# Mixture-of-experts dense phase: the rounded high half of the second hidden chunk is produced on ScalarE instead of VectorE, and the `hi1` semaphore is rewired

A Trainium2 kernel in raw Bass, reviewed for correctness before it was run.

## The reference

~~~python
import numpy as np
import jax
import jax.numpy as jnp
def _softmax(x, axis=-1):
    return jax.nn.softmax(x, axis=axis)
def _gelu(x):
    return jax.nn.gelu(x, approximate=True)
def _silu(x):
    return jax.nn.silu(x)
def _sigmoid(x):
    return jax.nn.sigmoid(x)
def _layernorm(x, axis=-1, eps=1e-05):
    m = jnp.mean(x, axis=axis, keepdims=True)
    v = jnp.var(x, axis=axis, keepdims=True)
    return (x - m) / jnp.sqrt(v + eps)
def _scatter_add(tgt, idx, src, axis=0):
    return tgt.at[idx].add(src)
def _segment_sum(src, seg, n):
    return jax.ops.segment_sum(src, seg, n)
kernel_name = 'mk_seq_postln_d2_jaxref_r8_61a16f'
def setup_inputs(seed: int=0):
    np.random.seed(seed)
    _w = jnp.asarray
    def _L0_attn_setup():
        import jax, jax.numpy as jnp
        import numpy as np
        CHUNK = 32
        NUM_HEADS = 4
        HEAD_K = 32
        HEAD_V = 32
        EPS = 1e-05
        def l2norm(x, eps=1e-06):
            return x * jax.lax.rsqrt(jnp.sum(x * x, axis=-1, keepdims=True) + eps)
        def causal_depthwise_conv(x, w):
            K = w.shape[1]
            l = x.shape[1]
            xp = jnp.pad(x, ((0, 0), (K - 1, 0), (0, 0)))
            return sum((w[:, k] * xp[:, k:k + l, :] for k in range(K)))
        def delta_rule_chunkwise(q, k, v, beta):
            b, h, l, dk = q.shape
            dv = v.shape[-1]
            c = CHUNK
            n = l // c
            q = l2norm(q)
            k = l2norm(k)
            v = v * beta[..., None]
            k_beta = k * beta[..., None]
            resh = lambda x: x.reshape(b, h, n, c, x.shape[-1])
            q, k, v, k_beta = map(resh, (q, k, v, k_beta))
            tri_strict = jnp.tril(jnp.ones((c, c), dtype=q.dtype), -1)
            attn = -(k_beta @ jnp.swapaxes(k, -1, -2)) * tri_strict
            def body(i, a):
                row = a[..., i, :]
                upd = jnp.einsum('bhnj,bhnjk->bhnk', row, a)
                return a.at[..., i, :].add(upd)
            attn = jax.lax.fori_loop(1, c, body, attn)
            attn = attn + jnp.eye(c, dtype=attn.dtype)
            u = attn @ v
            w = attn @ k_beta
            mask_causal = jnp.tril(jnp.ones((c, c), dtype=q.dtype), 0)
            S0 = jnp.zeros((b, h, dk, dv), dtype=q.dtype)
            to_front = lambda x: jnp.moveaxis(x, 2, 0)
            def step(S, inp):
                q_i, k_i, u_i, w_i = inp
                attn_i = q_i @ jnp.swapaxes(k_i, -1, -2) * mask_causal
                u_new = u_i - w_i @ S
                o_i = q_i @ S + attn_i @ u_new
                S = S + jnp.swapaxes(k_i, -1, -2) @ u_new
                return (S, o_i)
            S, o = jax.lax.scan(step, S0, (to_front(q), to_front(k), to_front(u), to_front(w)))
            o = jnp.moveaxis(o, 0, 2).reshape(b, h, l, dv)
            return (o, S)
        key = jax.random.key(seed)
        ks = jax.random.split(key, 12)
        b, l, d = (4, 512, 128)
        sc = 0.02
        return {'hidden_states': jax.random.normal(ks[0], (b, l, d), jnp.float32), 'Wq': jax.random.normal(ks[1], (128, 128), jnp.float32) * sc, 'Wk': jax.random.normal(ks[2], (128, 128), jnp.float32) * sc, 'Wv': jax.random.normal(ks[3], (128, 128), jnp.float32) * sc, 'conv_q': jax.random.normal(ks[4], (128, 4), jnp.float32) * 0.1, 'conv_k': jax.random.normal(ks[5], (128, 4), jnp.float32) * 0.1, 'conv_v': jax.random.normal(ks[6], (128, 4), jnp.float32) * 0.1, 'Wb': jax.random.normal(ks[7], (4, 128), jnp.float32) * sc, 'Wmix': jax.random.normal(ks[8], (4, 128), jnp.float32) * sc, 'norm_w': jnp.ones((32,), jnp.float32), 'Wo': jax.random.normal(ks[9], (128, 128), jnp.float32) * sc}
    _L0_attn_in = _L0_attn_setup()
    def _L0_ffn_setup():
        import jax, jax.numpy as jnp
        import numpy as np
        B, S, H, E, K = (4, 256, 128, 8, 2)
        key = jax.random.key(seed)
        k0, k1, k2, k3 = jax.random.split(key, 4)
        x = jax.random.normal(k0, (B, S, H), dtype=jnp.float32)
        router_w = jax.random.normal(k1, (E, H), dtype=jnp.float32) * np.float32(1.0 / np.sqrt(H))
        xav1 = np.float32(np.sqrt(2.0 / (2 * H + H)))
        w1 = jax.random.normal(k2, (E, 2 * H, H), dtype=jnp.float32) * xav1
        w2 = jax.random.normal(k3, (E, H, 2 * H), dtype=jnp.float32) * xav1
        return {'x': x, 'router_w': router_w, 'w1': w1, 'w2': w2}
    _L0_ffn_in = _L0_ffn_setup()
    def _L1_attn_setup():
        import math
        import jax, jax.numpy as jnp
        import numpy as np
        C = 8.0
        _MIN_RAD, _MAX_RAD = (0.9, 0.999)
        def block_diag_linear(x, w):
            B, T, D = x.shape
            H, bs, _ = w.shape
            xh = x.reshape(B, T, H, bs)
            return jnp.einsum('bthd,hde->bthe', xh, w).reshape(B, T, D)
        def linear_scan(a, b):
            def op(l, r):
                a1, b1 = l
                a2, b2 = r
                return (a1 * a2, a2 * b1 + b2)
            return jax.lax.associative_scan(op, (a, b), axis=1)[1]
        def _reference_tuple_inner(x, a_param, w_in, w_a):
            gate_x = jax.nn.sigmoid(block_diag_linear(x, w_in))
            gate_a = jax.nn.sigmoid(block_diag_linear(x, w_a))
            log_a = -C * jax.nn.softplus(a_param) * gate_a
            a = jnp.exp(log_a)
            multiplier = jnp.sqrt(1.0 - jnp.exp(2.0 * log_a))
            b = multiplier * (gate_x * x)
            y = linear_scan(a, b)
            h_last = y[:, -1, :]
            return (y, h_last)
        key = jax.random.key(seed)
        k1, k2, k3, k4 = jax.random.split(key, 4)
        B, T, D, H = (4, 512, 128, 8)
        bs = D // H
        x = jax.random.normal(k1, (B, T, D), dtype=jnp.float32)
        std = 1.0 / math.sqrt(bs)
        w_in = jax.random.normal(k2, (H, bs, bs), dtype=jnp.float32) * std
        w_a = jax.random.normal(k3, (H, bs, bs), dtype=jnp.float32) * std
        sp = jax.random.uniform(k4, (D,), dtype=jnp.float32, minval=-math.log(_MAX_RAD) / C, maxval=-math.log(_MIN_RAD) / C)
        a_param = jnp.log(jnp.exp(sp) - 1.0 + 1e-08)
        return {'x': x, 'a_param': a_param, 'w_in': w_in, 'w_a': w_a}
    _L1_attn_in = _L1_attn_setup()
    def _L1_ffn_setup():
        import jax, jax.numpy as jnp
        import numpy as np
        D_IN, D_HID = (128, 512)
        def _ternary(key, shape):
            return jax.random.randint(key, shape, -1, 2).astype(jnp.float32)
        def _tlin(x, w, s):
            return jnp.einsum('bsi,oi->bso', x, w) * s
        key = jax.random.key(seed)
        ks = jax.random.split(key, 12)
        inv = lambda fan: 1.0 / np.sqrt(fan).astype(np.float32)
        return {'x': jax.random.normal(ks[0], (4, 256, D_IN), dtype=jnp.float32), 'w1_w': _ternary(ks[1], (D_HID, D_IN)), 'w1_s': jax.random.uniform(ks[2], (D_HID,), dtype=jnp.float32) * inv(D_IN), 'w2_w': _ternary(ks[3], (D_HID, D_IN)), 'w2_s': jax.random.uniform(ks[4], (D_HID,), dtype=jnp.float32) * inv(D_IN), 'h1_w': _ternary(ks[5], (D_HID, D_HID)), 'h1_s': jax.random.uniform(ks[6], (D_HID,), dtype=jnp.float32) * inv(D_HID), 'h2_w': _ternary(ks[7], (D_HID, D_HID)), 'h2_s': jax.random.uniform(ks[8], (D_HID,), dtype=jnp.float32) * inv(D_HID), 'w3_w': _ternary(ks[9], (D_IN, D_HID)), 'w3_s': jax.random.uniform(ks[10], (D_IN,), dtype=jnp.float32) * inv(D_HID)}
    _L1_ffn_in = _L1_ffn_setup()
    _d = {'L0_attn_hidden_states': _L0_attn_in['hidden_states'], 'L0_attn_Wq': _L0_attn_in['Wq'], 'L0_attn_Wk': _L0_attn_in['Wk'], 'L0_attn_Wv': _L0_attn_in['Wv'], 'L0_attn_conv_q': _L0_attn_in['conv_q'], 'L0_attn_conv_k': _L0_attn_in['conv_k'], 'L0_attn_conv_v': _L0_attn_in['conv_v'], 'L0_attn_Wb': _L0_attn_in['Wb'], 'L0_attn_Wmix': _L0_attn_in['Wmix'], 'L0_attn_norm_w': _L0_attn_in['norm_w'], 'L0_attn_Wo': _L0_attn_in['Wo'], 'L0_ffn_router_w': _L0_ffn_in['router_w'], 'L0_ffn_w1': _L0_ffn_in['w1'], 'L0_ffn_w2': _L0_ffn_in['w2'], 'L1_attn_a_param': _L1_attn_in['a_param'], 'L1_attn_w_in': _L1_attn_in['w_in'], 'L1_attn_w_a': _L1_attn_in['w_a'], 'L1_ffn_w1_w': _L1_ffn_in['w1_w'], 'L1_ffn_w1_s': _L1_ffn_in['w1_s'], 'L1_ffn_w2_w': _L1_ffn_in['w2_w'], 'L1_ffn_w2_s': _L1_ffn_in['w2_s'], 'L1_ffn_h1_w': _L1_ffn_in['h1_w'], 'L1_ffn_h1_s': _L1_ffn_in['h1_s'], 'L1_ffn_h2_w': _L1_ffn_in['h2_w'], 'L1_ffn_h2_s': _L1_ffn_in['h2_s'], 'L1_ffn_w3_w': _L1_ffn_in['w3_w'], 'L1_ffn_w3_s': _L1_ffn_in['w3_s']}
    _x0 = _d['L0_attn_hidden_states']
    _d['L0_attn_hidden_states'] = jax.random.normal(jax.random.fold_in(jax.random.key(seed), 1), (4, 1024, 128), dtype=_x0.dtype)
    del _x0
    return _d
def reference(L0_attn_hidden_states, L0_attn_Wq, L0_attn_Wk, L0_attn_Wv, L0_attn_conv_q, L0_attn_conv_k, L0_attn_conv_v, L0_attn_Wb, L0_attn_Wmix, L0_attn_norm_w, L0_attn_Wo, L0_ffn_router_w, L0_ffn_w1, L0_ffn_w2, L1_attn_a_param, L1_attn_w_in, L1_attn_w_a, L1_ffn_w1_w, L1_ffn_w1_s, L1_ffn_w2_w, L1_ffn_w2_s, L1_ffn_h1_w, L1_ffn_h1_s, L1_ffn_h2_w, L1_ffn_h2_s, L1_ffn_w3_w, L1_ffn_w3_s):
    def _L0_attn_ref(hidden_states, Wq, Wk, Wv, conv_q, conv_k, conv_v, Wb, Wmix, norm_w, Wo):
        import jax, jax.numpy as jnp
        import numpy as np
        CHUNK = 32
        NUM_HEADS = 4
        HEAD_K = 32
        HEAD_V = 32
        EPS = 1e-05
        def l2norm(x, eps=1e-06):
            return x * jax.lax.rsqrt(jnp.sum(x * x, axis=-1, keepdims=True) + eps)
        def causal_depthwise_conv(x, w):
            K = w.shape[1]
            l = x.shape[1]
            xp = jnp.pad(x, ((0, 0), (K - 1, 0), (0, 0)))
            return sum((w[:, k] * xp[:, k:k + l, :] for k in range(K)))
        def delta_rule_chunkwise(q, k, v, beta):
            b, h, l, dk = q.shape
            dv = v.shape[-1]
            c = CHUNK
            n = l // c
            q = l2norm(q)
            k = l2norm(k)
            v = v * beta[..., None]
            k_beta = k * beta[..., None]
            resh = lambda x: x.reshape(b, h, n, c, x.shape[-1])
            q, k, v, k_beta = map(resh, (q, k, v, k_beta))
            tri_strict = jnp.tril(jnp.ones((c, c), dtype=q.dtype), -1)
            attn = -(k_beta @ jnp.swapaxes(k, -1, -2)) * tri_strict
            def body(i, a):
                row = a[..., i, :]
                upd = jnp.einsum('bhnj,bhnjk->bhnk', row, a)
                return a.at[..., i, :].add(upd)
            attn = jax.lax.fori_loop(1, c, body, attn)
            attn = attn + jnp.eye(c, dtype=attn.dtype)
            u = attn @ v
            w = attn @ k_beta
            mask_causal = jnp.tril(jnp.ones((c, c), dtype=q.dtype), 0)
            S0 = jnp.zeros((b, h, dk, dv), dtype=q.dtype)
            to_front = lambda x: jnp.moveaxis(x, 2, 0)
            def step(S, inp):
                q_i, k_i, u_i, w_i = inp
                attn_i = q_i @ jnp.swapaxes(k_i, -1, -2) * mask_causal
                u_new = u_i - w_i @ S
                o_i = q_i @ S + attn_i @ u_new
                S = S + jnp.swapaxes(k_i, -1, -2) @ u_new
                return (S, o_i)
            S, o = jax.lax.scan(step, S0, (to_front(q), to_front(k), to_front(u), to_front(w)))
            o = jnp.moveaxis(o, 0, 2).reshape(b, h, l, dv)
            return (o, S)
        x = hidden_states
        b, l, d = x.shape
        h, dk, dv = (NUM_HEADS, HEAD_K, HEAD_V)
        q = jax.nn.silu(causal_depthwise_conv(x @ Wq.T, conv_q))
        k = jax.nn.silu(causal_depthwise_conv(x @ Wk.T, conv_k))
        v = jax.nn.silu(causal_depthwise_conv(x @ Wv.T, conv_v))
        v_token = v.reshape(b, l, h, dv)
        qh = q.reshape(b, l, h, dk).transpose(0, 2, 1, 3)
        kh = k.reshape(b, l, h, dk).transpose(0, 2, 1, 3)
        vh = v_token.transpose(0, 2, 1, 3)
        beta = jax.nn.sigmoid(x @ Wb.T).transpose(0, 2, 1)
        o, S = delta_rule_chunkwise(qh, kh, vh, beta)
        o = o.transpose(0, 2, 1, 3)
        mix = jax.nn.sigmoid(x @ Wmix.T)[..., None]
        o = mix * o + (1.0 - mix) * v_token
        o = o * jax.lax.rsqrt(jnp.mean(o * o, axis=-1, keepdims=True) + EPS) * norm_w
        o = o.reshape(b, l, h * dv) @ Wo.T
        return o
    def _L0_ffn_ref(x, router_w, w1, w2):
        import jax, jax.numpy as jnp
        import numpy as np
        B, S, H, E, K = (4, 256, 128, 8, 2)
        bsz, seq, hidden = x.shape
        n_experts = w1.shape[0]
        tokens = x.reshape(-1, hidden)
        T = tokens.shape[0]
        logits = tokens @ router_w.T
        topv, topi = jax.lax.top_k(logits, K)
        w = jax.nn.softmax(topv, axis=-1).astype(tokens.dtype)
        gate = jnp.zeros((T, n_experts), tokens.dtype).at[jnp.arange(T)[:, None], topi].add(w)
        out = jnp.zeros_like(tokens)
        for e in range(n_experts):
            h = jax.nn.gelu(tokens @ w1[e].T, approximate=False)
            y = h @ w2[e].T
            out = out + gate[:, e:e + 1] * y
        return out.reshape(bsz, seq, hidden)
    def _L1_attn_ref(x, a_param, w_in, w_a):
        import math
        import jax, jax.numpy as jnp
        import numpy as np
        C = 8.0
        _MIN_RAD, _MAX_RAD = (0.9, 0.999)
        def block_diag_linear(x, w):
            B, T, D = x.shape
            H, bs, _ = w.shape
            xh = x.reshape(B, T, H, bs)
            return jnp.einsum('bthd,hde->bthe', xh, w).reshape(B, T, D)
        def linear_scan(a, b):
            def op(l, r):
                a1, b1 = l
                a2, b2 = r
                return (a1 * a2, a2 * b1 + b2)
            return jax.lax.associative_scan(op, (a, b), axis=1)[1]
        def _reference_tuple_inner(x, a_param, w_in, w_a):
            gate_x = jax.nn.sigmoid(block_diag_linear(x, w_in))
            gate_a = jax.nn.sigmoid(block_diag_linear(x, w_a))
            log_a = -C * jax.nn.softplus(a_param) * gate_a
            a = jnp.exp(log_a)
            multiplier = jnp.sqrt(1.0 - jnp.exp(2.0 * log_a))
            b = multiplier * (gate_x * x)
            y = linear_scan(a, b)
            h_last = y[:, -1, :]
            return (y, h_last)
        return _reference_tuple_inner(x, a_param, w_in, w_a)[0]
    def _L1_ffn_ref(x, w1_w, w1_s, w2_w, w2_s, h1_w, h1_s, h2_w, h2_s, w3_w, w3_s):
        import jax, jax.numpy as jnp
        import numpy as np
        D_IN, D_HID = (128, 512)
        def _ternary(key, shape):
            return jax.random.randint(key, shape, -1, 2).astype(jnp.float32)
        def _tlin(x, w, s):
            return jnp.einsum('bsi,oi->bso', x, w) * s
        h = jax.nn.silu(_tlin(x, w1_w, w1_s)) * _tlin(x, w2_w, w2_s)
        h = jax.nn.gelu(_tlin(h, h1_w, h1_s), approximate=False)
        h = jax.nn.gelu(_tlin(h, h2_w, h2_s), approximate=False)
        return _tlin(h, w3_w, w3_s)
    x = L0_attn_hidden_states
    x = _layernorm(x + _L0_attn_ref(x, L0_attn_Wq, L0_attn_Wk, L0_attn_Wv, L0_attn_conv_q, L0_attn_conv_k, L0_attn_conv_v, L0_attn_Wb, L0_attn_Wmix, L0_attn_norm_w, L0_attn_Wo), axis=-1)
    x = _layernorm(x + _L0_ffn_ref(x, L0_ffn_router_w, L0_ffn_w1, L0_ffn_w2), axis=-1)
    x = _layernorm(x + _L1_attn_ref(x, L1_attn_a_param, L1_attn_w_in, L1_attn_w_a), axis=-1)
    x = _layernorm(x + _L1_ffn_ref(x, L1_ffn_w1_w, L1_ffn_w1_s, L1_ffn_w2_w, L1_ffn_w2_s, L1_ffn_h1_w, L1_ffn_h1_s, L1_ffn_h2_w, L1_ffn_h2_s, L1_ffn_w3_w, L1_ffn_w3_s), axis=-1)
    return x
_drawn_inputs = setup_inputs
def setup_inputs(seed=0):
    import zlib
    import numpy as np
    out = dict(_drawn_inputs(seed))
    spreads = {'L0_attn_norm_w': (1.0, 0.2)}
    factors = {'L1_ffn_w1_w': 8.0,
     'L1_ffn_w1_s': 8.0,
     'L1_ffn_w2_w': 8.0,
     'L1_ffn_w2_s': 8.0,
     'L1_ffn_h1_w': 8.0,
     'L1_ffn_h1_s': 8.0,
     'L1_ffn_h2_w': 8.0,
     'L1_ffn_h2_s': 8.0,
     'L1_ffn_w3_w': 8.0,
     'L1_ffn_w3_s': 8.0}
    for name, (base, spread) in spreads.items():
        noise = np.random.default_rng([zlib.crc32(name.encode()), seed]).standard_normal(out[name].shape)
        drawn = base * np.exp(spread * noise) if base else spread * noise
        out[name] = jnp.asarray(drawn.astype(out[name].dtype))
    for name, factor in factors.items():
        out[name] = (out[name] * factor).astype(out[name].dtype)
    return out
~~~

## The kernel before

This version passed the check below.

Parts that the change does not touch are left out, as marked.

~~~python
from contextlib import ExitStack
import numpy as np
import concourse.bass as bass
import concourse.mybir as mybir
from concourse.alu_op_type import AluOpType as ALU
F32 = mybir.dt.float32
F32R = mybir.dt.float32r
U32 = mybir.dt.uint32
ACT = mybir.ActivationFunctionType
AX = mybir.AxisListType
B, L, D = 4, 1024, 128
NH, DK, C = 4, 32, 32
TOK = 128
NT = L // TOK
W = B * TOK
CN = TOK // C
CT = B * CN
NC = NT * CT
TAPS = 4
HALO = TAPS - 1
E, HID = 8, 256
HC = HID // 128
FF = 512
FC = FF // 128
LN_EPS, RMS_EPS, L2_EPS = 1e-5, 1e-5, 1e-6
WF = 2 * FF + 2 * FC * FF + FC * 128
WM = 2 * E * HID
PIECE = 512
NPIECE = (WM + WF) // PIECE
PIECES = ((0, 1), (2, 3), (4, 5), (6, 7, 8), (9, 10, 11), (12,), (13, 14, 15), (16, 17, 18))
PIECE_BUF = tuple(p % 2 for p in range(NPIECE))
LEAD = 5
SP_STEPS = 26
SK, SQ, SV, SATT, SKT, SVT = range(6)
NPACK = 6
C_ID, C_MEAN, C_HEAD, C_CAUSAL, C_EYE, C_SEL = 0, 128, 256, 384, 416, 448
N_CONST = C_SEL + E
V_S1, V_S2, V_HS1, V_HS2, V_S3, V_NORM, V_AP = 0, 4, 8, 12, 16, 17, 18
V_EPS, V_L2E, N_VEC = 19, 20, 21
def build(nc, io):
    ctx = ExitStack()
    with ctx:
# ... lines 43 to 54 left out
        def ps(name):
            return ctx.enter_context(nc.psum_tensor(name, [128, 512], F32))
        def sem(name):
            return ctx.enter_context(nc.semaphore(name))
# ... lines 59 to 129 left out
        kq = [[a1[:, :], a2[:, :]], [over(n, [128, W], F32, at_fb + 12288 + 2048 * i)[:, :] for i, n in enumerate(("k1", "q1"))]]
        squ = [[a3[:, :], a4[:, :]], [hf[:, 0, :], hf[:, 1, :]]]
        btanh = [a5[:, :], yg[:, 0, :]]
        btran = [oT[:, :], yg[:, 1, :]]
# ... lines 134 to 137 left out
        O_UP, O_DN = 0, E * HID
        NM = WM // PIECE
# ... lines 140 to 147 left out
        CENTRED = tuple(range((WM - O_DN) // PIECE)) + (NM,)
# ... lines 149 to 155 left out
        names = """w_in cst_in conv_in x_in pk_half pk_stored pk_loaded tb_in fw_in ws_in0 ws_in1 ws_hi ws_lo xs_in tt_stored
            ws_sum ws_mean ws_cen s3_row s3_read cen_ready w3_scaled wo_sum wo_mean wo_cen
            wtap_f wtap_hi wtap_done xt_hi xt_ready
            beta_proj qkv_proj qkv_act sq_done ss_done rs_ln rs_act kq_done kt_done vt_done kexp_done kexp_dve gram_done
            bt_ready beta_tmp beta_tok_done gram_read
            inv_in tinit t_mul t_step t_turned t_ready s_zero sp_step
            texp_ready m2_done wu_ready m4_done qp_step os_done s_ready o_copied
            mixl_done mix_act mix_o o_ready osq_done oss_done ors_done og_done wo_done x1_hi
            r_done lg_ready tk1 tk2 tk3 tk4 tk5 th_done tk6 tk7 gate_ready gtp_done gt_hi gt_ready
            gbp_done gb_ready up_done gelu_done hi1 lo0 lo1 dn_done yg_ready acc_ready
            lru_proj lru_t lru_a lru_m lru_l lru_mult lru_gx lru_b lru_scan hst_ready x3_hi x3_ready
            g_done u_done g_act glu_f glu_hi fa_ready h1_done h1_act h1_hi fb_ready h2_done h2_act h2_hi f2_ready f2_last
            w3_done out_stored""".split()
        S = {n: sem(n) for n in names}
        for n in "1234":
            for k in ("d", "sq", "var", "rs", "x"):
                S[k + n] = sem(f"ln{n}_{k}")
        S["y3"], S["mu3"] = sem("ln3_y"), sem("ln3_mu")
        START = """m2_done wu_ready qp_step os_done s_ready o_copied x1 d2
            dn_done lo0 lo1 gelu_done yg_ready acc_ready gb_ready w3_done gt_ready rs3 d3 lg_ready mix_act
            hst_ready out_stored fa_ready h1_done h2_done fb_ready x4 o_ready rs4 d4 x3_ready
            g_act glu_f""".split()
        CREDIT = {n: 1 for n in START}
        def after(name, n):
            return S[name], n + CREDIT.get(name, 0)
        block = ctx.enter_context(nc.Block())
        V, A, P, G = nc.vector, nc.scalar, nc.tensor, nc.gpsimd
        def rep(ap, axis, n):
            shape = list(ap.shape)
            shape[axis] = n
            return ap.broadcast_to(shape)
        def heads(n):
            return rep(cst[:, C_HEAD:C_HEAD + 128].rearrange("p (o h c) -> p o h c", o=1, h=NH), 1, n)
        def f32(ap):
            return ap.bitcast(F32)
        def by_seq(ap):
            return ap.rearrange("p (b n) -> p b n", b=B)
        LN_EXP, LN, SILU = "natural_log_exp_and_others", "natural_log", "silu_and_others"
# ... lines 194 to 349 left out
        def _(pe):
# ... lines 351 to 357 left out
                return ap.rearrange("p h c -> p (h c)")
            def beta(t):
                pe.wait_ge(S["xs_in"], 16 * t + 16)
                if t < LEAD:
                    need(pe, "bt_ready", t)
                elif t != LEAD + 1:
                    need(pe, "gram_read", 2 * t)
                    if t == NT - 1:
                        pe.wait_ge(*after("gb_ready", E))
                mm(by_seq(bank[beta_bank(t)][:, :]), wsm[:, 0, :], xs[:, :, HALO:HALO + TOK]).then_inc(S["beta_proj"], 1)
            def project(t, m):
                pe.wait_ge(S["xt_ready"], t + 1)
                if t < LEAD:
                    need(pe, "qkv_act", 3 * (t - 1) + m + 1)
                elif m < 2:
                    need(pe, "rs_ln", 2 * (t - 1) + m + 1)
                    if t == NT - 1:
                        pe.wait_ge(*after("gelu_done", 3 * E))
                elif t != LEAD + 1:
                    need(pe, "gram_read", 2 * (t - 1) + 1)
                    if t == NT - 1:
                        pe.wait_ge(*after("yg_ready", E))
                o = project_bank(t, m)
                xh, xl = xsh[x_slot(t)], xsl[x_slot(t)]
                for k in range(TAPS):
                    i = mm3(by_seq(bank[o][:, :]), wtaph[:, m, k, :], wtapl[:, m, k, :],
                            xh[:, :, k:k + TOK], xl[:, :, k:k + TOK], start=k == 0, stop=k == TAPS - 1)
                i.then_inc(S["qkv_proj"], 1)
            def squares(t):
                for m in range(2):
                    pe.wait_ge(S["sq_done"], 2 * t + m + 1)
                    need(pe, "rs_ln", 2 * (t - 1) + m + 1)
                    mm(bank[4 + m][:, :], head_w, squ[slot(t)][m]).then_inc(S["ss_done"], 1)
            def gram(t, g):
                pe.wait_ge(S["kq_done"], 2 * t + 2)
                if t == NT - 1 and g:
                    pe.wait_ge(S["kexp_dve"], 1)
# ... lines 395 to 450 left out
                           flat(pk[:, b * CN + n, SATT:SKT + 1, :]))
                i.then_inc(S["m4_done"], 1)
                pe.wait_ge(*after("o_copied", k))
                for b in range(B):
                    mm(bank[2][:, b * 64:(b + 1) * 64], flat(spread[:, 2 * b + 1, :, :]),
                       flat(pk[:, b * CN + n, SATT:SKT + 1, :]), start=b == 0, stop=False, skip=True)
            def delta_state(t, n):
                k = CN * t + n
                pe.wait_ge(*after("qp_step", 2 * k + 2))
                pe.wait_ge(*after("s_ready", k))
                for b in range(B):
                    i = mm(bank[2][:, b * 64:(b + 1) * 64], flat(sexp[:, b, :, :]),
                           flat(qpc[:, b, :, :]), start=False, stop=b == B - 1, skip=True)
                i.then_inc(S["os_done"], 1)
            def up(t, e):
                pe.wait_ge(*after("x1", t + 1))
                for c in range(HC):
                    pe.wait_ge(*after("gelu_done", 3 * (E * t + e) - 1 + c if e else 3 * E * t))
                    o = O_UP + e * HID + c * 128
                    mm3(bank[4 + c][:, :], wmh[:, o:o + 128], wml[:, o:o + 128], x1h[:, :], x1l[:, :])\
                        .then_inc(S["up_done"], 1)
            def gate_rows(t, e):
                pe.wait_ge(*after("gt_ready", t + 1))
                pe.wait_ge(*after("gb_ready", E * t + e))
                mm(bank[7][:, :], sel[:, e:e + 1].broadcast_to([128, 128]), gtT[:, :]).then_inc(S["gbp_done"], 1)
            def down(t, e):
                pe.wait_ge(*after("lo0", E * t + e + 1))
                pe.wait_ge(*after("yg_ready", E * t + e))
                for c in range(HC):
                    o, sh, sl = O_DN + (e * HC + c) * 128, high_slot(e) + c, low_slot(e) + c
                    if c == 1 and e == E - 1:
                        pe.wait_ge(S["hi1"], E * t + e + 1)
                        mm(bank[6][:, :], wml[:, o:o + 128], fbh[:, sh, :], start=False, stop=False)
                        mm(bank[6][:, :], wmh[:, o:o + 128], fbh[:, sh, :], start=False, stop=False)
                        pe.wait_ge(*after("lo1", E * t + e + 1))
                        i = mm(bank[6][:, :], wmh[:, o:o + 128], fbl[:, sl, :], start=False, stop=True)
                        break
                    if c == 1:
                        pe.wait_ge(*after("lo1", E * t + e + 1))
                    i = mm3(bank[6][:, :], wmh[:, o:o + 128], wml[:, o:o + 128], fbh[:, sh, :], fbl[:, sl, :],
                            start=c == 0, stop=c == HC - 1)
                i.then_inc(S["dn_done"], 1)
            def mix_gate(a):
                pe.wait_ge(S["x_in"], 16 * a + 16)
                mm(by_seq(bank[3][:, :]), wsm[:, 1, :], xv).then_inc(S["mixl_done"], 1)
            def head_sums(a):
                pe.wait_ge(S["osq_done"], a + 1)
                pe.wait_ge(*after("o_copied", CN * a + CN))
                mm(bank[2][:, :], head_w, a2[:, :]).then_inc(S["oss_done"], 1)
            def attention_out(a):
# ... lines 501 to 558 left out
            def ramp3(m, a, s):
# ... lines 560 to 578 left out
                var_product("3", m, m2, 1)
                pe.wait_ge(*after("d3", m + 1))
                pe.wait_ge(*after("rs3", 2 * m + 1))
            def dense(m, a, f, inv=0):
                if a is not None:
                    pe.wait_ge(*after("lg_ready", a))
                    if isinstance(m, int) and m == 0:
                        pe.wait_ge(S["qkv_act"], 3 * (LEAD + 2))
# ... lines 587 to 591 left out
                for e in range(E):
# ... lines 593 to 610 left out
                    if f is not None and e == E - 1:
                        if a is not None:
                            pe.wait_ge(*after("mix_act", a + 1))
                        var_product("4", f, f2, 3)
                if m is not None:
                    down(m, E - 1)
            def output_product(f):
                for c in range(FC):
                    pe.wait_ge(S["f2_ready"], FC * f + c + 1)
                    w = O_W3 + c * 128
                    i = mm3(bank[6][:, :], wfh[:, w:w + 128], wfl[:, w:w + 128], fah[:, c, :], fal[:, c, :],
                            start=c == 0, stop=c == FC - 1)
                i.then_inc(S["w3_done"], 1)
            def glu(f, c):
                pe.wait_ge(*after("g_act", FC * f + max(c - 1, 0)))
# ... lines 626 to 629 left out
                if c == 1:
                    pe.wait_ge(*after("d4", f if not isinstance(f, int) or f < NT - 1 else f - 1))
                    pe.wait_ge(*after("yg_ready", E * (f + 2 if not isinstance(f, int) or f < NT - 2 else NT)))
                mm3(bank[up_bank(c)][:, :], wfh[:, u:u + 128], wfl[:, u:u + 128], x3h[:, :], x3l[:, :])\
                    .then_inc(S["u_done"], 1)
            def hidden(f, o, base, xh, xl, ready, done, chunks=range(FC)):
                for c, p in [(c, p) for c in chunks for p in (o, o + 1)]:
                    if o == 0 and p == 0:
                        pe.wait_ge(*after(ready, FC * f + c + 1))
                    if base == O_H2 and c == 0:
                        pe.wait_ge(S["h1_act"], FC * f + p + 1)
                    w = base + c * FF + p * 128
                    i = mm3(bank[4 + p][:, :], wfh[:, w:w + 128], wfl[:, w:w + 128], xh[:, c, :], xl[:, c, :],
                            start=c == 0, stop=c == FC - 1)
                    if c == FC - 1:
                        i.then_inc(S[done], 1)
            def tails(f, m, a, l, inv=0):
                if f is not None:
                    last = f + 2 if m is not None else NT
                    if isinstance(f, int) and f == 0:
                        pe.wait_ge(S["ws_lo"], NPIECE)
                    pe.wait_ge(*after("x3_ready", f + 1))
                    pe.wait_ge(*after("gelu_done", 3 * E * last))
                    glu(f, 0)
                if f is not None:
                    pe.wait_ge(*after("gb_ready", E * last))
                    glu(f, 1)
                if a is not None:
                    head_sums(a)
                if f is not None:
                    glu(f, 2)
                if m is not None:
                    var_product("2", m, m2, 1)
                if f is not None:
                    glu(f, 3)
                    pe.wait_ge(*after("g_act", FC * f + FC - 1))
                    pe.wait_ge(*after("glu_f", FC * f + FC - 1))
                    hidden(f, 0, O_H1, fah, fal, "fa_ready", "h1_done")
                    pe.wait_ge(*after("glu_f", FC * f + FC))
                if a is not None:
                    if l is not None:
                        pe.wait_ge(*after("rs4", 2 * l + 1))
# ... lines 672 to 680 left out
                if f is not None:
                    hidden(f, 0, O_H2, fbh, fbl, "fb_ready", "h2_done", range(2))
                if m is not None:
                    pe.wait_ge(S["lru_t"], 2 * m + 2)
# ... lines 685 to 687 left out
                if f is not None:
                    hidden(f, 0, O_H2, fbh, fbl, "fb_ready", "h2_done", range(2, FC))
                if m is not None:
                    var_product("3", m, m2, 1)
                if f is not None:
                    hidden(f, 2, O_H2, fbh, fbl, "fb_ready", "h2_done")
                if a is not None:
                    gate_turn(a)
# ... lines 696 to 698 left out
                if m is not None and not leaving:
                    pe.wait_ge(*after("d3", m + 1))
                    pe.wait_ge(*after("rs3", 2 * m + 1))
            def drain(l, f):
                def output_part(t, c, low_first=True):
# ... lines 704 to 720 left out
                output_part(l, 2)
                output_part(l, 3).then_inc(S["w3_done"], 1)
                glu(f, 2)
                var_product("4", l, f2, 3)
# ... lines 725 to 739 left out
                for c in range(FC - 1):
                    output_part(f, c)
                output_part(f, FC - 1, False).then_inc(S["w3_done"], 1)
                for g in range(2):
                    c = slice(g * W // 2, (g + 1) * W // 2)
# ... lines 745 to 748 left out
        def _(act):
# ... lines 750 to 753 left out
            def heads_in(t, m):
# ... lines 755 to 757 left out
                if t == NT - 1 and m == 0:
                    act.wait_ge(*after("dn_done", E))
                    act.wait_ge(*after("yg_ready", E))
                if m < 2:
                    need(act, "kq_done", 2 * p + 2)
# ... lines 763 to 816 left out
            def mix_tanh(a):
                act.wait_ge(S["mixl_done"], a + 1)
                act.wait_ge(*after("x1", a))
                A.activation(a4[:, :], bank[3][:, :], ACT.Tanh, scale=0.5).then_inc(S["mix_act"], 1)
            def head_squares(a):
                act.wait_ge(*after("o_ready", a + 1))
# ... lines 823 to 911 left out
            def dense(m, a, f, inv=0):
                for e in range(E):
                    if m is not None:
                        k = E * m + e
                        s = high_slot(e)
                        act.wait_ge(S["up_done"], HC * k + 1)
                        act.wait_ge(*after("lo0", k))
                        if e == 0 and f is not None:
                            act.wait_ge(S["f2_ready"], FC * f + 3)
                        A.activation(hf[:, 0, :], bank[4][:, :], ACT.Gelu).then_inc(S["gelu_done"], 1)
                        act.wait_ge(*after("dn_done", E * m + max(e - 1, 0)))
                        if e == 0 and isinstance(m, int) and m in (0, 1):
                            act.wait_ge(S["gram_done"], 2 * (LEAD + 2 + m))
                        if e == 1 and isinstance(m, int) and m in (0, 1):
                            act.wait_ge(S["pk_stored"], 16 * (LEAD + 1 + m))
                        A.activation(fbh[:, s, :], bank[4][:, :], ACT.Gelu).then_inc(S["gelu_done"], 1)
                        act.wait_ge(S["up_done"], HC * k + 2)
                        act.wait_ge(*after("lo1", k))
                        if e == 0 and f is not None:
                            act.wait_ge(S["f2_ready"], FC * f + 4)
                        A.activation(hf[:, 1, :], bank[5][:, :], ACT.Gelu).then_inc(S["gelu_done"], 1)
                        act.wait_ge(S["gbp_done"], k + 1)
                        act.wait_ge(*after("yg_ready", E * m + max(e - 1, 0)))
                        A.activation(gb[:, e % 2, :], bank[7][:, :], ACT.Copy).then_inc(S["gb_ready"], 1)
                    if a is not None and e == 5:
                        mix_tanh(a)
                    if f is not None and e == 3:
                        square("4", f, f1, f2)
                if f is not None:
                    A.preload_act_table_set(LN)
                    rstd_ln("4", f, 3, f3)
            def silu(f, c):
                act.wait_ge(S["g_done"], FC * f + c + 1)
                act.wait_ge(*after("glu_f", FC * f + max(c - 1, 0)))
                A.activation(gb[:, c % 2, :], bank[gate_bank(c)][:, :], ACT.Silu,
                             scale=vec[:, V_S1 + c:V_S1 + c + 1]).then_inc(S["g_act"], 1)
            def gelu(f, o, done, acted, v, free, n):
                act.wait_ge(S[done], FC * f + o + 1 + (1 if done in START else 0))
                act.wait_ge(*after(free, n))
                A.activation(hf[:, o % 2, :], bank[4 + o][:, :], ACT.Gelu, scale=vec[:, v + o:v + o + 1])\
                    .then_inc(S[acted], 1)
            def gelu1(f, o):
# ... lines 954 to 962 left out
            def tails(f, m, a, l, inv=0):
                F_, M_, A_, L_ = f is not None, m is not None, a is not None, l is not None
                if F_:
                    A.preload_act_table_set(SILU)
                    act.wait_ge(*after("yg_ready", E * (f + 2 if M_ else NT) - 1))
                    silu(f, 0)
                if A_:
                    head_squares(a)
                if F_:
                    act.wait_ge(*after("yg_ready", E * (f + 2 if M_ else NT)))
                    silu(f, 1)
                if M_:
# ... lines 975 to 1048 left out
        def _(pool):
            for name, n in CREDIT.items():
                pool.sem_inc(S[name], n)
            pool.wait_ge(S["cst_in"], 16)
            def solve(p, rows):
                apm, tpm = apms[p], tpms[p // 3]
                for j in rows:
                    n, k, done = C - 1 - j, j + 1, (C - 1) * p + j
                    if j == 0:
                        pool.wait_ge(S["inv_in"], p + 1)
                        pool.wait_ge(S["tinit"], 2 * p + 2)
                    need(pool, "t_step", done)
                    m = tmp[:, 0:n * k].rearrange("p (i k) -> p i k", i=n)
                    a = rep(apm[:, j, j + 1:C].rearrange("p (i o) -> p i o", o=1), 2, k)
                    r = rep(tpm[:, j:j + 1, 0:k], 1, n)
                    G.tensor_tensor(m, a, r, ALU.mult).then_inc(S["t_mul"], 1)
                    pool.wait_ge(S["t_mul"], done + 1)
                    o = tpm[:, j + 1:C, 0:k]
                    G.tensor_tensor(o, o, m, ALU.subtract).then_inc(S["t_step"], 1)
            def solve_init(p):
                tpm = tpms[p // 3]
                if p == 3:
                    pool.wait_ge(S["ws_lo"], NPIECE)
                    pool.wait_ge(S["qkv_proj"], 3 * NT)
                else:
                    need(pool, "t_turned", p)
                G.memset(tpm[:, :, :], 0.0).then_inc(S["tinit"], 1)
                pool.wait_ge(S["tinit"], 2 * p + 1)
                G.memset(tpm[:, :, :].rearrange("p i k -> p (i k)")[:, 0:C * C:C + 1], 1.0).then_inc(S["tinit"], 1)
            solve_init(0)
            solve(0, range(C - 1))
            def t_spread(a, n):
                if isinstance(a, int) and a == 0:
                    pool.wait_ge(S["gram_done"], 2 * LEAD - 2)
                    pool.wait_ge(S["t_ready"], 1)
                    src = ttps[0][:, 0:CT, :].rearrange("p (b n) c -> p b n c", b=B)
                else:
                    pool.wait_ge(S["tb_in"], 16 * a)
                    src = tb
                pool.wait_ge(*after("m2_done", CN * a + max(n - 1, 0)))
                G.tensor_tensor(texp[:, n % 2, :, :, :], rep(src[:, :, n:n + 1, :], 2, NH), heads(B), ALU.mult)\
                    .then_inc(S["texp_ready"], 1)
# ... lines 1091 to 1095 left out
                t_spread(a, 2)
                solve(1, range(5, 11))
                t_spread(a, 3)
                solve(1, range(11, C - 1))
            def ramp2(a, s):
                t_spread(a + 1, 0)
                t_spread(a + 1, 1)
                solve_init(2)
                solve(2, range(6))
            def ramp3(m, a, s):
                solve(2, range(13, 19))
                t_spread(a + 1, 0)
                t_spread(a + 1, 1)
                solve(2, range(19, C - 1))
            def dense(m, a, f, inv=0):
                for e in range(E):
                    if m is not None:
                        k = E * m + e
                        pool.wait_ge(S["hi1"], k + 1)
                        sh, sl = high_slot(e) + 1, low_slot(e) + 1
                        G.tensor_tensor(fbl[:, sl, :], hf[:, 1, :], f32(fbh[:, sh, :]), ALU.subtract)\
                            .then_inc(S["lo1"], 1)
                        if e:
                            pool.wait_ge(*after("yg_ready", k))
                            if e == 1:
                                pool.wait_ge(*after("d2", m))
                            else:
                                pool.wait_ge(*after("acc_ready", (E - 1) * m + e - 1))
                            G.tensor_tensor(acc[:, :], (x1 if e == 1 else acc)[:, :], yg[:, (e - 1) % 2, :], ALU.add)\
                                .then_inc(S["acc_ready"], 1)
                    if a is not None and e in (1, 3):
                        t_spread(a, e // 2 + 2)
                    if inv == 1 and e == 0:
                        solve_init(3)
                    if isinstance(m, int) and m == 0 and e < E - 1:
                        solve(2, range(6 + e, 7 + e))
                    if inv == 1 and e >= 3:
# ... lines 1133 to 1137 left out
            def tails(f, m, a, l, inv=0):
                if f is not None:
                    for c in range(FC):
                        pool.wait_ge(S["glu_hi"], FC * f + c + 1)
                        G.tensor_tensor(fal[:, c, :], hf[:, c % 2, :], f32(fah[:, c, :]), ALU.subtract)\
                            .then_inc(S["fa_ready"], 1)
                    if inv == 2:
# ... lines 1145 to 1147 left out
                    for o in range(FC):
                        if inv == 2 and o == 2:
                            solve(3, range(7, 11))
                        if inv == 4 and o == 2:
                            solve(3, range(20, 24))
                        pool.wait_ge(S["h1_hi"], FC * f + o + 1)
                        G.tensor_tensor(fbl[:, o, :], hf[:, o % 2, :], f32(fbh[:, o, :]), ALU.subtract)\
                            .then_inc(S["fb_ready"], 1)
                if a is not None and (not isinstance(a, int) or a < NT - 1):
                    t_spread(a + 1, 0)
                    t_spread(a + 1, 1)
                if f is not None:
                    for o in range(FC):
                        pool.wait_ge(S["h2_hi"], FC * f + o + 1)
                        G.tensor_tensor(fal[:, o, :], hf[:, o % 2, :], f32(fah[:, o, :]), ALU.subtract)\
                            .then_inc(S["f2_ready"], 1)
            def drain(l, f):
                for c in range(FC):
                    pool.wait_ge(S["glu_hi"], FC * f + c + 1)
                    G.tensor_tensor(fal[:, c, :], hf[:, c % 2, :], f32(fah[:, c, :]), ALU.subtract)\
                        .then_inc(S["fa_ready"], 1)
                for o in range(FC):
                    pool.wait_ge(S["h1_hi"], FC * f + o + 1)
                    G.tensor_tensor(fbl[:, o, :], hf[:, o % 2, :], f32(fbh[:, o, :]), ALU.subtract)\
                        .then_inc(S["fb_ready"], 1)
                for o in range(FC - 1):
                    pool.wait_ge(S["h2_hi"], FC * f + o + 1)
                    G.tensor_tensor(fal[:, o, :], hf[:, o % 2, :], f32(fah[:, o, :]), ALU.subtract)\
                        .then_inc(S["f2_ready"], 1)
            schedule(pool, (ramp1, ramp2, ramp3), dense, tails, drain)
        @block.vector
        def _(dve):
# ... lines 1180 to 1351 left out
            def gated(m, e):
                k = E * m + e
                dve.wait_ge(*after("dn_done", k + 1))
                dve.wait_ge(*after("gb_ready", k + 1))
                dve.wait_ge(*after("acc_ready", (E - 1) * m + max(e - 1, 0)))
                tt(yg[:, e % 2, :], bank[6][:, :], gb[:, e % 2, :], ALU.mult).then_inc(S["yg_ready"], 1)
            def mix(a):
                dve.wait_ge(*after("o_copied", CN * a + CN))
                dve.wait_ge(*after("mix_act", a + 1))
                stt(a3[:, :], a4[:, :], 1.0, a3[:, :], ALU.add, ALU.mult).then_inc(S["mix_o"], 1)
            def mix_end(a):
# ... lines 1363 to 1391 left out
            def attention_sum(a):
                dve.wait_ge(*after("gelu_done", 3 * E * a))
                scale("1", a, bank[3], a4, x1).then_inc(S["x1_hi"], 1)
            def attention_high(a):
# ... lines 1396 to 1404 left out
            def top_two(a):
                dve.wait_ge(S["r_done"], a + 1)
                V.tensor_copy(lg[:, :, :], bank[2][:, 0:B * E].rearrange("p (b e) -> p b e", b=B))\
                    .then_inc(S["lg_ready"], 1)
                dve.wait_ge(*after("lg_ready", a + 1))
                V.memset(mf[:, :, :], 0.0)
                for b in range(B):
# ... lines 1412 to 1437 left out
            def gate_rows(a):
                dve.wait_ge(S["gtp_done"], a + 1)
                V.tensor_copy(gtT[0:E, :], bank[3][0:E, :]).then_inc(S["gt_hi"], 1)
                dve.wait_ge(S["gt_hi"], a + 1)
                tt(gtT[32:32 + E, :], bank[3][0:E, :], f32(gtT[0:E, :]), ALU.subtract).then_inc(S["gt_ready"], 1)
            def ramp1(a, s):
                delta_spread(a, 0)
# ... lines 1445 to 1500 left out
            def dense(m, a, f, inv=0):
                if a is not None:
                    delta_spread(a, 0)
                for e in range(E):
# ... lines 1505 to 1511 left out
                    if inv == 1 and e == 2:
                        solve_in(3)
                    if inv == 1 and e == 4:
                        solve_out(2)
                    if inv == 1 and e == 5:
                        solve_weight(2)
                    if inv == 5 and e == 5:
                        solve_out(3)
                    if inv == 5 and e == 6:
                        solve_weight(3)
                    if m is not None:
                        k = E * m + e
                        sh, sl = high_slot(e), low_slot(e)
                        dve.wait_ge(*after("gelu_done", 3 * k + 2))
                        dve.wait_ge(*after("dn_done", E * m + max(e - 1, 0)))
                        if e == 0 and isinstance(m, int) and m in (0, 1):
                            dve.wait_ge(S["pk_half"], 16 * (m + 1))
                        tt(fbl[:, sl, :], hf[:, 0, :], f32(fbh[:, sh, :]), ALU.subtract).then_inc(S["lo0"], 1)
                        dve.wait_ge(*after("gelu_done", 3 * k + 3))
                        V.tensor_copy(fbh[:, sh + 1, :], hf[:, 1, :]).then_inc(S["hi1"], 1)
                    if m is not None and e == E - 1:
                        gated(m, e - 1)
                    if a is not None:
                        (delta_out if e % 2 else delta_qp)(a, e // 2)
                    if e == 0 and f is not None:
                        dve.wait_ge(*after("w3_done", f + 1))
                        dve.wait_ge(*after("out_stored", 16 * f))
                        tt(f1[:, :], bank[6][:, :], x3[:, :], ALU.add).then_inc(S["d4"], 1)
                    if e == 0:
                        x = m - 1 if m is not None else f + 1 if f is not None else NT
                        if not isinstance(x, int) or 0 <= x < NT:
                            if f is not None:
                                dve.wait_ge(*after("d4", f + 1))
                            scale("3", x, m1, m3, x3).then_inc(S["x3_hi"], 1)
                            dve.wait_ge(S["x3_hi"], 2 * x + 1)
                            V.tensor_copy(x3h[:, :], x3[:, :]).then_inc(S["x3_hi"], 1)
                            dve.wait_ge(S["x3_hi"], 2 * x + 2)
                            tt(x3l[:, :], x3[:, :], f32(x3h[:, :]), ALU.subtract).then_inc(S["x3_ready"], 1)
# ... lines 1550 to 1559 left out
                if m is not None:
                    dve.wait_ge(*after("acc_ready", (E - 1) * (m + 1)))
                    dve.wait_ge(*after("yg_ready", E * (m + 1)))
                    tt(m1[:, :], acc[:, :], yg[:, (E - 1) % 2, :], ALU.add).then_inc(S["d2"], 1)
            def tails(f, m, a, l, inv=0):
                F_, M_, A_, L_ = f is not None, m is not None, a is not None, l is not None
                def glu(c):
# ... lines 1567 to 1571 left out
                    if c == 0:
                        dve.wait_ge(*after("lo1", E * (f + 2 if M_ else NT)))
                    dve.wait_ge(*after("fa_ready", FC * f + max(c - 1, 0)))
                    stt(hf[:, c % 2, :], bank[up_bank(c)][:, :], vec[:, V_S2 + c:V_S2 + c + 1],
                        gb[:, c % 2, :], ALU.mult, ALU.mult).then_inc(S["glu_f"], 1)
                    dve.wait_ge(*after("glu_f", k + 1))
                    V.tensor_copy(fah[:, c, :], hf[:, c % 2, :]).then_inc(S["glu_hi"], 1)
                def hi(o, acted, done, dst, used, n):
                    dve.wait_ge(S[acted], FC * f + o + 1)
                    dve.wait_ge(*after(used, n))
                    V.tensor_copy(dst[:, o, :], hf[:, o % 2, :]).then_inc(S[done], 1)
                def hi1(o):
                    if F_:
                        hi(o, "h1_act", "h1_hi", fbh, "h2_done", FC * f)
# ... lines 1586 to 1629 left out
            def drain(l, f):
# ... lines 1631 to 1640 left out
                def high(acted, n, done, dst, o):
                    dve.wait_ge(*after(acted, n) if acted == "glu_f" else (S[acted], n))
                    V.tensor_copy(dst[:, o, :], hf[:, o % 2, :]).then_inc(S[done], 1)
                product(0)
                dve.wait_ge(*after("w3_done", l + 1))
                dve.wait_ge(*after("out_stored", 16 * l))
                tt(f1[:, :], bank[2][:, :], x3[:, :], ALU.add).then_inc(S["d4"], 1)
# ... lines 1648 to 1658 left out
                dve.wait_ge(S["h2_hi"], FC * f + FC)
                tt(fal[:, FC - 1, :], hf[:, 1, :], f32(fah[:, FC - 1, :]), ALU.subtract).then_inc(S["f2_last"], 1)
                halves = [slice(g * W // 2, (g + 1) * W // 2) for g in range(2)]
                dve.wait_ge(*after("w3_done", f + 1))
                dve.wait_ge(*after("out_stored", 16 * f))
                for c in halves:
# ... lines 1665 to 1669 left out
def _layout(a):
    f = lambda n: np.asarray(a[n], dtype=np.float32)
    T = lambda m: np.ascontiguousarray(m.T)
# ... lines 1673 to 1703 left out
    vec[:, V_NORM] = np.tile(f("L0_attn_norm_w"), NH)
# ... lines 1705 to 1715 left out
def program(nc, ins):
    io = {n: nc.dram_tensor(f"in_{n}", v.shape, F32, kind="ExternalInput").ap() for n, v in ins.items()}
    io["out"] = nc.dram_tensor("out_0", (128, NT * W), F32, kind="ExternalOutput").ap()
    io["pack"] = nc.dram_tensor("pack", (128, NC, NPACK - 1, C), F32, kind="Internal").ap()
    io["tt"] = nc.dram_tensor("tt", (128, NC, C), F32, kind="Internal").ap()
# ... lines 1721 to 1731 left out
~~~

## The change

The split of each expert's second hidden chunk into high and low parts used a VectorE copy of `hf[:, 1, :]` into `fbh`. The change has ScalarE evaluate the Gelu a second time from `bank[5]` straight into `fbh[:, s + 1, :]`, as it already does for the first chunk, which takes one instruction per expert off VectorE. `hi1` is now raised by ScalarE and joins the credited semaphores. New `hi1` waits hold TensorE back from `bank[5]` until the second read is done.

~~~diff
--- before.py
+++ after.py
@@ -171,9 +171,9 @@
             for k in ("d", "sq", "var", "rs", "x"):
                 S[k + n] = sem(f"ln{n}_{k}")
         S["y3"], S["mu3"] = sem("ln3_y"), sem("ln3_mu")
         START = """m2_done wu_ready qp_step os_done s_ready o_copied x1 d2
-            dn_done lo0 lo1 gelu_done yg_ready acc_ready gb_ready w3_done gt_ready rs3 d3 lg_ready mix_act
+            dn_done hi1 lo0 lo1 gelu_done yg_ready acc_ready gb_ready w3_done gt_ready rs3 d3 lg_ready mix_act
             hst_ready out_stored fa_ready h1_done h2_done fb_ready x4 o_ready rs4 d4 x3_ready
             g_act glu_f""".split()
         CREDIT = {n: 1 for n in START}
         def after(name, n):
@@ -372,8 +372,9 @@
                 elif m < 2:
                     need(pe, "rs_ln", 2 * (t - 1) + m + 1)
                     if t == NT - 1:
                         pe.wait_ge(*after("gelu_done", 3 * E))
+                        pe.wait_ge(*after("hi1", E))
                 elif t != LEAD + 1:
                     need(pe, "gram_read", 2 * (t - 1) + 1)
                     if t == NT - 1:
                         pe.wait_ge(*after("yg_ready", E))
@@ -465,8 +466,10 @@
             def up(t, e):
                 pe.wait_ge(*after("x1", t + 1))
                 for c in range(HC):
                     pe.wait_ge(*after("gelu_done", 3 * (E * t + e) - 1 + c if e else 3 * E * t))
+                    if c:
+                        pe.wait_ge(*after("hi1", E * t + e))
                     o = O_UP + e * HID + c * 128
                     mm3(bank[4 + c][:, :], wmh[:, o:o + 128], wml[:, o:o + 128], x1h[:, :], x1l[:, :])\
                         .then_inc(S["up_done"], 1)
             def gate_rows(t, e):
@@ -478,9 +481,9 @@
                 pe.wait_ge(*after("yg_ready", E * t + e))
                 for c in range(HC):
                     o, sh, sl = O_DN + (e * HC + c) * 128, high_slot(e) + c, low_slot(e) + c
                     if c == 1 and e == E - 1:
-                        pe.wait_ge(S["hi1"], E * t + e + 1)
+                        pe.wait_ge(*after("hi1", E * t + e + 1))
                         mm(bank[6][:, :], wml[:, o:o + 128], fbh[:, sh, :], start=False, stop=False)
                         mm(bank[6][:, :], wmh[:, o:o + 128], fbh[:, sh, :], start=False, stop=False)
                         pe.wait_ge(*after("lo1", E * t + e + 1))
                         i = mm(bank[6][:, :], wmh[:, o:o + 128], fbl[:, sl, :], start=False, stop=True)
@@ -649,8 +652,9 @@
                     if isinstance(f, int) and f == 0:
                         pe.wait_ge(S["ws_lo"], NPIECE)
                     pe.wait_ge(*after("x3_ready", f + 1))
                     pe.wait_ge(*after("gelu_done", 3 * E * last))
+                    pe.wait_ge(*after("hi1", E * last))
                     glu(f, 0)
                 if f is not None:
                     pe.wait_ge(*after("gb_ready", E * last))
                     glu(f, 1)
@@ -929,8 +933,9 @@
                         act.wait_ge(*after("lo1", k))
                         if e == 0 and f is not None:
                             act.wait_ge(S["f2_ready"], FC * f + 4)
                         A.activation(hf[:, 1, :], bank[5][:, :], ACT.Gelu).then_inc(S["gelu_done"], 1)
+                        A.activation(fbh[:, s + 1, :], bank[5][:, :], ACT.Gelu).then_inc(S["hi1"], 1)
                         act.wait_ge(S["gbp_done"], k + 1)
                         act.wait_ge(*after("yg_ready", E * m + max(e - 1, 0)))
                         A.activation(gb[:, e % 2, :], bank[7][:, :], ACT.Copy).then_inc(S["gb_ready"], 1)
                     if a is not None and e == 5:
@@ -1110,9 +1115,9 @@
             def dense(m, a, f, inv=0):
                 for e in range(E):
                     if m is not None:
                         k = E * m + e
-                        pool.wait_ge(S["hi1"], k + 1)
+                        pool.wait_ge(*after("hi1", k + 1))
                         sh, sl = high_slot(e) + 1, low_slot(e) + 1
                         G.tensor_tensor(fbl[:, sl, :], hf[:, 1, :], f32(fbh[:, sh, :]), ALU.subtract)\
                             .then_inc(S["lo1"], 1)
                         if e:
@@ -1526,10 +1531,8 @@
                         dve.wait_ge(*after("dn_done", E * m + max(e - 1, 0)))
                         if e == 0 and isinstance(m, int) and m in (0, 1):
                             dve.wait_ge(S["pk_half"], 16 * (m + 1))
                         tt(fbl[:, sl, :], hf[:, 0, :], f32(fbh[:, sh, :]), ALU.subtract).then_inc(S["lo0"], 1)
-                        dve.wait_ge(*after("gelu_done", 3 * k + 3))
-                        V.tensor_copy(fbh[:, sh + 1, :], hf[:, 1, :]).then_inc(S["hi1"], 1)
                     if m is not None and e == E - 1:
                         gated(m, e - 1)
                     if a is not None:
                         (delta_out if e % 2 else delta_qp)(a, e // 2)
~~~

## The check

The check is the build for the chip, then a run in the instruction-level simulator with its race detector on. The run must end, and the outputs must be finite and agree with the reference within bounds. The ways it can end:

A. it passes
B. a data race: two accesses to the same memory (SBUF, PSUM or DRAM) that nothing orders, a PSUM bank conflict among them
C. a semaphore race: a wait that different increments can meet, or an increment or clear that is not ordered with a wait and can change what the wait sees
D. deadlock or hang: instructions wait on each other for ever, whether the build finds the cycle, the simulator stops, or the run times out
E. NaN or inf turns up in an output or on the way
F. wrong values: finite, but they differ from the reference by more than the check allows
G. a read of memory that was never written or still holds another tile's data, or an access out of bounds
H. the build refuses the kernel: no space, an operand or instruction that the hardware rules do not allow, or a check of the builder such as low-precision accumulation
I. the chip stops the program with an error

## The review, before the run

**PSUM bank 5.** ScalarE now reads it twice, and `gelu_done` covers only the first read.
- In `up`, chunk 1 waits `after("hi1", E * t + e)`, which is the previous expert's second read.
- `project` for the last tile waits for `hi1` at `E`, and `tails` waits for `E * last`.
- PE itself waits `after("hi1", E * t + e + 1)` in the last `down`, so later PE writes follow by program order. Safe.

**Counts.** `hi1` gets one credit from Pool and one increment per expert from ScalarE. Every visible wait on it now goes through `after`. The wait in `up` refers to the expert before, so it adds no cycle. Pool's `lo1` for expert k needs `hi1` k+1, and ScalarE's next `hf[:, 1, :]` write needs `lo1`. No deadlock found.

**`hf[:, 1, :]`.** The VectorE reader is gone. In the dense phase Pool is the only reader left, and `after("lo1", k)` guards the rewrite from one expert to the next. Safe.

**`fbh[:, s + 1, :]` in steady state.** Earlier on ScalarE stand the `dn_done` wait (expert e-2 consumed), `lo1` at k (Pool's reads), and, for e = 0 with f present, `f2_ready` at `FC * f + 4` (the h2 products have finished). Safe.

**Numerics.** Both Gelus read the same PSUM data. The low part is still `hf` minus the rounded value, as for chunk 0. Safe.

**Overlays for m = 0 and 1.** This is the doubtful place. `kq[1]` sits at `at_fb + 12288`, and one tile of `pk` is 16 × 6 × 32 × 4 = 12288 bytes. So a `pk` buffer very probably occupies the first 12288 bytes of the `fb` area, with k1 and q1 behind it.

The existing guards fit one layout, with `fbl` in bytes 0–8191 and `fbh` in 8192–16383:
- At e = 0 ScalarE waits only `gram_done` before `fbh`. That suits k1/q1 (`fbh` slots 2 and 3), not `pk`.
- At e = 0 VectorE waits `pk_half` at `16 * (m + 1)` before `fbl`. Half of `pk` is 6144 bytes, which covers `fbl` slots 0 and 1.
- At e = 1 ScalarE waits `pk_stored` before the other `fbh` pair, at 8192–12287.

On this layout the new ScalarE write at e = 0 lands on q1 behind `gram_done`, and at e = 1 behind `pk_stored`. Both look ordered.

Pool's write to `fbl[:, sl, :]` with `sl = low_slot(e) + 1` is different. At e = 0 this is the second slot, bytes 2048–4095, inside the half of `pk` that the `pk_half` DMA reads.

Before the change Pool waited `hi1`, which VectorE raised after `dve.wait_ge(S["pk_half"], 16 * (m + 1))` in its own program. That chain made Pool's write follow the DMA.

Now `hi1` comes from ScalarE. Its path for k = 0 is `up_done`, `gram_done` at 14, a trivial `lo1`, then the Gelus. None of these implies that the store completed: `gram_done` only says that the products feeding `pk` are finished, while the copy and the store come later. VectorE's `pk_half` wait still stands before `lo0`, which Pool does not wait for, but no longer before `hi1`.

Pool's visible code has no `pk_half` wait. Its other waits before this point (`tb_in`, `m2_done`, `t_step` and others) concern other tiles or buffers. The same gap returns at k = 8 for m = 1, where `pk_half` must reach 32. At e = 1 Pool is still covered, since `hi1` now follows ScalarE's `pk_stored` wait.

So a DMA read of `pk` and Pool's `tensor_tensor` write into `fbl` have no order at e = 0 of m = 0 and 1. A race detector should report this before any wrong value shows. It fails to be a race only if the omitted layout differs or an omitted wait restores the order.

Least trust: Pool's `pool.wait_ge(*after("hi1", k + 1))` at e = 0 for the first two tiles.

A 15%, B 75%, C 2%, D 2%, E 1%, F 3%, G 1%, H 1%, I 0%.

Forecast: B.

## The result

The version failed with a data race.

~~~text
RaceCondition: Single-core race (core 0)
WRITE(fbl_107) without proper synchronization with prior op READ(pk2_130) which is DVE instruction #227, but this WRITE is only synchronized with DVE instructions through #224.
Prior Instruction I-6998 : DVE StreamTranspose wait:S[qkv_act]>=21 out=[dt.float32@pk2_130_set+160:[[3072, 128], [192, 16], [1, 32]]] in=[dt.float32@pk2_130_set+64:[[3072, 128], [192, 16], [1, 32]]]  update:S[vt_done]++1
Current Instruction I-5836 :  PL TensorTensor wait:S[hi1]>=2 out=[dt.float32r@fbl_107_set+512:[[2048, 128], [1, 512]]] in=[dt.float32@hf_79_set+512:[[1024, 128], [1, 512]], dt.float32@fbh_108_set+1536:[[2048, 128], [1, 512]]] op=AluOpType.subtract  update:S[lo1]++1
~~~

## The repair

A later version passed the same check. Against the failing version:

~~~diff
--- before.py
+++ after.py
@@ -1111,18 +1111,20 @@
                 solve(2, range(13, 19))
                 t_spread(a + 1, 0)
                 t_spread(a + 1, 1)
                 solve(2, range(19, C - 1))
             def dense(m, a, f, inv=0):
                 for e in range(E):
                     if m is not None:
                         k = E * m + e
                         pool.wait_ge(*after("hi1", k + 1))
+                        if e == 0 and isinstance(m, int) and m in (0, 1):
+                            pool.wait_ge(S["pk_half"], 16 * (m + 1))
                         sh, sl = high_slot(e) + 1, low_slot(e) + 1
                         G.tensor_tensor(fbl[:, sl, :], hf[:, 1, :], f32(fbh[:, sh, :]), ALU.subtract)\
                             .then_inc(S["lo1"], 1)
                         if e:
                             pool.wait_ge(*after("yg_ready", k))
                             if e == 1:
                                 pool.wait_ge(*after("d2", m))
                             else:
                                 pool.wait_ge(*after("acc_ready", (E - 1) * m + e - 1))
~~~

## Why

**The fault.** The change moves the raising of `hi1` from VectorE to ScalarE. `hi1` is the only wait that stands directly before Pool's write into `fbl`, and at e = 0 no other printed wait on Pool concerns `pk2`.

The message fixes the trip. Pool waits `hi1` at 2. `after("hi1", k + 1)` adds one credit, so k = 0, which is e = 0 of m = 0. Its output starts at `fbl_107_set+512`, so `sl` = 1. With 4-byte elements that is bytes 2048–4095 of a row of 2048 elements.

The other party is a VectorE `StreamTranspose` on `pk2`. It reads from element 64 (`SV` times 32), writes from element 160 (`SVT` times 32) and raises `vt_done`. It waits `qkv_act` at 21. At three increments per tile, 21 is the last increment of tile 6, which is `LEAD + 1`.

`pk2` and `fbl` therefore overlay each other. The declarations are left out. If `pk2` starts at byte 0 of `fbl`, the transpose reads 128 bytes at 256 + 768·i. The blocks at 2560 (i = 3) and 3328 (i = 4) fall inside Pool's range.

**Order before.** In one VectorE program stood `dve.wait_ge(S["pk_half"], 16 * (m + 1))`, then the `lo0` subtraction, then the copy with `.then_inc(S["hi1"], 1)`. Pool's wait on `hi1` inherited that position and the `pk_half` wait.

**Order after.** `hi1` follows ScalarE's waits. For this trip they are `up_done`, `gram_done` at 2 · 7 = 14, and credited or trivial ones. In the visible code `gram` waits `kq_done`, which concerns keys and queries; nothing shown waits `vt_done`. So Pool may write while the transpose of the values is still to come. The detector puts it this way: the write is synchronized with VectorE only through #224, and the transpose is #227. VectorE's own `pk_half` wait remains, but it now stands before `lo0` and no longer before `hi1`, and in the printed code Pool does not wait for `lo0`.

**The repair.** It adds `pool.wait_ge(S["pk_half"], 16 * (m + 1))` on Pool, under the same condition that VectorE uses, before the write. Pool then waits itself for `pk_half`, by its name and its steps of 16 the store of half of a `pk` tile, instead of inheriting the wait. The repaired version passed the whole check, so the order covers the reported transpose as well. The path from the transpose to `pk_half` presumably runs through the issue of the store, and that line is left out. This is a cure: it restores the edge that the old `hi1` carried. The condition also covers m = 1 (`hi1` at 10, `pk_half` at 32). The printed message shows only m = 0.

The repair leaves the edits of the change in place. The credit on `hi1`, the new TensorE waits in `project`, `up` and `tails`, and the second Gelu all stay in the repaired version.

**Not settled.** The report names the VectorE read alone. Whether the store's own read of `pk2`, or the transpose's write, was also unordered with Pool was not reported separately. Which chain gives Pool its order through #224 is not visible either.

## On a chip

Yes, it could do harm: Pool could overwrite values in `pk2` before VectorE has transposed them, or the transpose could write into the fresh `fbl` slot, and wrong numbers could follow. This rests on the Trainium skill's architecture overview, which says that engines run in parallel, synchronize only through semaphores, and that unsynced access to the same memory is a real hazard. Whether the timing on a chip would ever bring the two together is not run.

## The review in hindsight

The review named the letter and the place: Pool's `pool.wait_ge(*after("hi1", k + 1))` at e = 0. The deciding step was to ask what the old `hi1` carried besides the copy: "VectorE raised after `dve.wait_ge(S["pk_half"], 16 * (m + 1))` in its own program". The review then went through ScalarE's waits and found none that replaced it. Its layout guess was borne out in the part that matters: Pool's range is slot 1 of `fbl`, and the other party is a `pk` tile.

There is one gap. The review named "a DMA read of `pk`" as the other party, whereas the tool reported VectorE's own transpose; the store's read was neither confirmed nor refuted. `vt_done` in the semaphore list and the pack slot `SVT` hint at a separate step that fills that slot, though the engine that does it was not printed, and for tile 6 the printed lines of `gram` wait `kq_done` alone. A semaphore raised by VectorE also ordered Pool after VectorE's earlier instructions, and moving it lost that along with the store. The missing edge and its cure are the same for both parties.

## What to carry to other kernels

When the raising of a semaphore moves to another engine, list every wait and every earlier access that the old engine had in front of the increment; each waiter may have relied on any of them. A DMA that the old engine had merely issued is not ordered by that increment; look for a wait on the DMA's own semaphore. For each waiter, check the bytes it writes against every earlier user of that memory, overlaid buffers included. Where the new engine lacks a wait or an earlier access that the waiter needs, restore that order, on the waiter itself or on the new engine before the increment, for example with the same wait under the same trip condition.
